# A change to a kernel

A Trainium2 kernel in raw Bass. Each change is traced through the code before it is run; then its result is given, and at the end why.

## The inputs

From the reference program:

~~~python
kernel_name = 'mk_macaron_d1_jaxref_r2_a18db4'
~~~

The reference program's inputs, by name, type and shape:

~~~text
L0_attn_x: float32 [8, 1024, 512]
L0_attn_Wq: float32 [256, 512]
L0_attn_Wk: float32 [256, 512]
L0_attn_Wv: float32 [512, 512]
L0_attn_Wog: float32 [512, 512]
L0_attn_Wi: float32 [8, 512]
L0_attn_bi: float32 [8]
L0_attn_Wf: float32 [8, 512]
L0_attn_bf: float32 [8]
L0_attn_ln_w: float32 [512]
L0_attn_ln_b: float32 [512]
L0_attn_Wout: float32 [512, 512]
L0_ffn_U1: float32 [512, 128]
L0_ffn_V1: float32 [128, 2048]
L0_ffn_b1: float32 [2048]
L0_ffn_U2: float32 [2048, 128]
L0_ffn_V2: float32 [128, 512]
L0_ffn_b2: float32 [512]
~~~

## The kernel

This version passes the check below. Parts that the changes do not touch are left out, as marked.

~~~python
from contextlib import ExitStack
import concourse.bass as bass
from concourse import mybir
P = 128
F32 = mybir.dt.float32
F32R = mybir.dt.float32r
ALU = mybir.AluOpType
ACT = mybir.ActivationFunctionType
LN_EPS = 1e-5
CELL_EPS = 1e-6
CAP = 15.0
class At:
    def __init__(self, pair, offset):
        self.pair, self.offset = pair, offset
    def __add__(self, k):
        return At(self.pair, self.offset + k)
    @property
    def parity(self):
        return self.offset % 2
    def count(self, per_step, more=0):
        return self.pair * (2 * per_step) + (self.offset * per_step + more)
    def turn(self):
        return self.pair + self.offset // 2
def as_f32(ap):
    return ap.bitcast(F32)
def ffn_phase(nc, name, x_in, x_out, weights):
    T, D = x_in.shape
    TOK = 512
    TILES = TOK // P
    KD = D // P
    FT = weights["V1"].shape[1] // P
    NB = T // TOK
# ... lines 33 to 42 stand in the diff
    with ExitStack() as ctx:
        def sb(label, shape, dt=F32):
            return ctx.enter_context(nc.sbuf_tensor(f"{name}_{label}", shape, dt))
        def sem(label):
            return ctx.enter_context(nc.semaphore(f"{name}_{label}"))
        x_ld = sb("x_ld", [P, 2, TILES, D])
        xb = sb("xb", [P, 2, TILES, D])
        xn = sb("xn", [P, TILES, D])
        xt_hi = sb("xt_hi", [P, KD, TOK], F32R)
        xt_lo = sb("xt_lo", [P, KD, TOK], F32R)
# ... lines 53 to 61 left out
        to_bank = [ctx.enter_context(nc.psum_tensor(f"{name}_to{i}", [P, 512], F32)) for i in range(2)]
        p_bank = ctx.enter_context(nc.psum_tensor(f"{name}_pb", [P, TOK], F32))
        q_bank = ctx.enter_context(nc.psum_tensor(f"{name}_qb", [P, TOK], F32))
# ... lines 65 to 67 left out
        xn_done, xb_done = sem("xn_done"), sem("xb_done")
        turned, xt_hi_done, xt_lo_done = sem("turned"), sem("xt_hi_done"), sem("xt_lo_done")
        p_done, p_hi_done, p_lo_done = sem("p_done"), sem("p_hi_done"), sem("p_lo_done")
        h_done, gelu_done, h_hi_done, h_lo_done = sem("h_done"), sem("gelu_done"), sem("h_hi_done"), sem("h_lo_done")
        h_used, q_hi_done, q_lo_done = sem("h_used"), sem("q_hi_done"), sem("q_lo_done")
        o_done, y_done, stored = sem("o_done"), sem("y_done"), sem("stored")
# ... lines 74 to 79 left out
        def steps(eng, front, step):
            front(At(0, 0))
            step(At(0, 0), True, True, True)
            with eng.Fori(0, NB // 2 - 2) as pair:
                for u in (1, 2):
                    step(At(pair, u), False, True, True)
            step(At(0, NB - 3), False, True, True)
            step(At(0, NB - 2), False, True, False)
            step(At(0, NB - 1), False, False, False)
        @block.sync
        def _(sp):
            def load(n):
                sp.dma_start(x_ld[:, n.parity], src_of(n, src)).then_inc(loaded[n.parity], 16)
# ... lines 93 to 112 stand in the diff
            def front(n, first=False):
                pool.wait_ge(stats_done, n.count(TILES, TILES))
                nc.gpsimd.tensor_tensor(veps[:, :], mv[:, :, 1], weights["ln_eps"][:, 0:TILES], ALU.add).then_inc(veps_done, 1)
                pool.wait_ge(veps_done, n.count(1, 1))
                nc.gpsimd.tensor_tensor(rstd[:, :], veps[:, :], minus_half[:, 0:TILES], ALU.pow).then_inc(rstd_done, 1)
                if not first:
                    pool.wait_ge(y_done, (n + -1).count(TILES))
                for j in range(TILES):
                    nc.gpsimd.tensor_tensor(xb[:, n.parity, j], x_ld[:, n.parity, j], b2_half[:, :], ALU.add)\
                        .then_inc(xb_done, 1)
# ... lines 123 to 128 left out
        def _(act):
            def turn(n, k):
                act.wait_ge(turned, n.count(KD, k + 1))
                nc.scalar.activation(xt_hi[:, k], to_bank[k % 2][:, :], ACT.Copy).then_inc(xt_hi_done, 1)
# ... lines 133 to 144 left out
            def step(n, first, ahead, stats_ahead):
# ... lines 146 to 164 left out
        def _(dve):
# ... lines 166 to 177 left out
            def turn(n, k):
                dve.wait_ge(xt_hi_done, n.count(KD, k + 1))
                nc.vector.tensor_tensor(xt_lo[:, k], to_bank[k % 2][:, :], as_f32(xt_hi[:, k]), ALU.subtract)\
                    .then_inc(xt_lo_done, 1)
# ... lines 182 to 184 left out
            def residual(n, j):
                if j == 0:
                    dve.wait_ge(xb_done, n.count(TILES, TILES))
                    dve.wait_ge(stored, n.count(16))
                dve.wait_ge(o_done, n.count(TILES, j + 1))
                nc.vector.tensor_tensor(y_out[:, j], to_bank[j % 2][:, :], xb[:, n.parity, j], ALU.add)\
                    .then_inc(y_done, 1)
            def front(n):
# ... lines 193 to 202 left out
                for i, k in enumerate(MATRICES):
                    dve.wait_ge(w_rounded, i + 1)
                    nc.vector.scalar_tensor_tensor(w[k][1][:, :], weights[k][:, :], 0.5 if k == "V2" else 1.0,
                                                   as_f32(w[k][0][:, :]), ALU.mult, ALU.subtract).then_inc(w_split, 1)
# ... lines 207 to 210 left out
            def step(n, first, ahead, stats_ahead):
                for j in range(FT):
                    moments_of = STATS_AT.index(j - 1) if stats_ahead and j - 1 in STATS_AT else None
                    if moments_of is not None:
                        dve.wait_ge(stats_raw, (n + 2).count(TILES, moments_of + 1))
                    dve.wait_ge(h_hi_done, n.count(FT, j + 1))
                    nc.vector.tensor_tensor(h_lo[:, j % RING], h[:, j % RING], as_f32(h_hi[:, j % RING]), ALU.subtract)\
                        .then_inc(h_lo_done, 1)
                    if moments_of is not None:
                        tile_moments(moments_of)
                    if stats_ahead and j in STATS_AT:
                        tile_stats(n + 2, STATS_AT.index(j))
                    if ahead and 0 <= j - NORM_AT < TILES:
# ... lines 224 to 231 stand in the diff
                dve.wait_ge(q_hi_done, n.count(1, 1))
                nc.vector.tensor_tensor(q_lo[:, :], q_bank[:, :], as_f32(q_hi[:, :]), ALU.subtract).then_inc(q_lo_done, 1)
                if not ahead:
                    for j in range(TILES):
                        residual(n, j)
            steps(dve, front, step)
        @block.tensor
        def _(pe):
# ... lines 240 to 243 left out
            def turn(n, k, first=False):
                if k == 0:
                    pe.wait_ge(xn_done, n.count(TILES, TILES))
                    if not first:
                        pe.wait_ge(y_done, (n + -1).count(TILES))
                if k >= 2:
                    pe.wait_ge(xt_lo_done, n.count(KD, k - 1))
                for j in range(TILES):
                    last = nc.tensor.transpose(to_bank[k % 2][:, j * P:(j + 1) * P], xn[:, j, k * P:(k + 1) * P], ident[:, :])
                last.then_inc(turned, 1)
            def p_product(n):
                pe.wait_ge(p_lo_done, n.count(1))
                for k in range(KD):
                    pe.wait_ge(xt_lo_done, n.count(KD, k + 1))
                    last = product(p_bank[:, :], u1_hi[:, k * P:(k + 1) * P], u1_lo[:, k * P:(k + 1) * P],
# ... lines 259 to 268 left out
            def q_product(n, j):
# ... lines 270 to 273 left out
                last = product(q_bank[:, :], u2_hi[:, r], u2_lo[:, r], h_hi[:, j % RING], h_lo[:, j % RING],
                               j == 0, j == FT - 1)
                last.then_inc(h_used, 1)
            def o_product(n, j, behind_turn):
                if j == 0:
                    pe.wait_ge(q_lo_done, n.count(1, 1))
                if j < 2 and behind_turn:
                    pe.wait_ge(xt_lo_done, (n + 1).count(KD, KD - 1 + j))
                else:
                    pe.wait_ge(y_done, n.count(TILES, j - 1))
                t = slice(j * P, (j + 1) * P)
                product(to_bank[j % 2][:, :], q_hi[:, t], q_lo[:, t], v2_hi[:, :], v2_lo[:, :], True, True)\
                    .then_inc(o_done, 1)
            def front(n):
                for k in range(KD):
                    turn(n, k, first=True)
                pe.wait_ge(w_split, 1)
                p_product(n)
                pe.wait_ge(w_split, len(MATRICES))
            def step(n, first, ahead, stats_ahead):
                for j in range(FT + LAG):
                    if j < FT:
# ... lines 296 to 303 stand in the diff
                        turn(n + 1, TURN_AT.index(j))
                if not ahead:
                    for j in range(TILES):
                        o_product(n, j, False)
            steps(pe, front, step)
def mlstm_phase(nc, x_in, x_out, seq, weights):
    T, D = x_in.shape
    H = 8
    DK, DV = 32, D // H
    DV1 = DV + 1
    C = P
    TOK = 2 * C
    KD = D // P
    G = 2
    HG = H // G
    NS = T // TOK
    GATES = 40
    ROWS = 72
# ... lines 322 to 325 left out
    with ExitStack() as ctx:
# ... lines 327 to 342 left out
        xt_hi, xt_lo = sb("xt_hi", [P, KD, TOK], F32R), sb("xt_lo", [P, KD, TOK], F32R)
# ... lines 344 to 349 left out
        v1 = sb("v1", [P, 2, 2, H, DV1])
        og = sb("og", [P, D])
# ... lines 352 to 362 left out
        state_bd = sb("state_bd", [P, G, HG, DV1])
        den, rden = sb("den", [P, G, HG]), sb("rden", [P, G, HG])
        h, ho = sb("h", [P, D]), sb("ho", [P, D])
        h_stats, h_mv, h_veps, h_rstd = sb("h_stats", [P, 6]), sb("h_mv", [P, 2]), sb("h_veps", [P, 1]), sb("h_rstd", [P, 1])
        hot_hi, hot_lo = sb("hot_hi", [P, KD, C], F32R), sb("hot_lo", [P, KD, C], F32R)
        keep_m, keep_c = sb("keep_m", [H, 1]), sb("keep_c", [P, 1])
        wb = [psum(f"wb{i}", [P, 512]) for i in range(2)]
        gb = psum("gb", [P, 512])
# ... lines 371 to 376 stand in the diff
            d_bc_done e_done wt_done s_done a_done n_done den_step h_done c_mm c_done keep_c_done keep_c_turned bd_done
            h_stats_raw h_stats_done h_veps_done h_rstd_done h_norm_done h_scaled_done ho_done
            hot_mm hot_hi_done hot_lo_done y_mm y_done stored res_loaded q_bd_done"""
        S = {k: sem(k) for k in names.split()}
        ln_loaded = [sem("ln_loaded0"), sem("ln_loaded1")]
        CHAIN = 14
        MADE = 9
        sel_head, sel_part, mask, head_mask = (weights[k] for k in ("sel_head", "sel_part", "mask", "head_mask"))
# ... lines 385 to 398 left out
        def _(sp):
# ... lines 400 to 405 left out
            def step(n, res, ln):
                if ln:
                    sp.wait_ge(S["turned"], (n + 1).count(2, 2))
                    load_ln(n + 3)
                sp.wait_ge(S["y_done"], n.count(2, 2))
                sp.dma_start(part(n, dst), y_out[:, :, :]).then_inc(S["stored"], 16)
                if res:
                    load_res(n + 1)
# ... lines 414 to 425 left out
        def _(pool):
# ... lines 427 to 444 left out
            def spread(n, c):
                if c == 1 and n.parity == 1:
                    pool.wait_ge(S["keep_c_done"], n.turn() + 1)
                for g in range(G):
                    pool.wait_ge(S["c_done"], n.count(4, 2 * c + g + 1))
                    nc.gpsimd.tensor_tensor(state_bd[:, g], state[:, g].unsqueeze(1).broadcast_to([P, HG, DV1]),
                                            head_mask[:, :].unsqueeze(2).broadcast_to([P, HG, DV1]), ALU.mult)\
                        .then_inc(S["bd_done"], 1)
            def h_rstd_of(n, c):
                pool.wait_ge(S["h_stats_done"], n.count(2, c + 1))
                nc.gpsimd.tensor_tensor(h_veps[:, :], h_mv[:, 1:2], weights["cell_eps"][:, 0:1], ALU.add).then_inc(S["h_veps_done"], 1)
                pool.wait_ge(S["h_veps_done"], n.count(2, c + 1))
                nc.gpsimd.tensor_tensor(h_rstd[:, :], h_veps[:, :], minus_half[:, 0:1], ALU.pow).then_inc(S["h_rstd_done"], 1)
            def front(n):
                x_rstd(At(0, 0))
                x_rstd(At(0, 1))
# ... lines 461 to 463 left out
            def step(n, ahead, ln_ahead):
                if ln_ahead:
                    x_rstd(n + 2)
                spread(n, 0)
# ... lines 468 to 475 stand in the diff
        @block.scalar
        def _(act):
            for k in ("gate", "qk", "vo", "out"):
                act.wait_ge(weights["cell_loaded"][k], 16)
                nc.scalar.activation(w[k][0][:, :], staged[:, offsets[k]:offsets[k] + sizes[k]], ACT.Copy)\
                    .then_inc(S["w_rounded"], 1)
# ... lines 482 to 488 stand in the diff
                for i, r in enumerate((0, 32)):
                    nc.scalar.activation(gate[:, i], gb[r:r + H, 0:TOK], ACT.Tanh, bias=weights["gate_bias"][r:r + H, :],
                                         scale=1.0 / CAP).then_inc(S["tanh_done"], 1)
            def q_evac(n):
                act.wait_ge(S["q_mm"], n.count(1, 1))
                nc.scalar.activation(q_s[:, :], wb[0][:, :], ACT.Copy, scale=QK_SCALE).then_inc(S["q_done"], 1)
            def q_spread(n):
                act.wait_ge(S["q_done"], n.count(1, 1))
                act.wait_ge(S["s_done"], n.count(4))
                for j in range(HG):
                    nc.scalar.activation(q_bd[:, :, :, j], q_s[:, :, :].rearrange("p g (c t) -> p g c t", c=2), ACT.Copy,
                                         scale=head_mask[:, j:j + 1]).then_inc(S["q_bd_done"], 1)
            def k_evac(n):
                act.wait_ge(S["k_mm"], n.count(1, 1))
                nc.scalar.activation(k_t[:, n.parity], wb[1][:, :], ACT.Copy).then_inc(S["k_done"], 1)
            def v_evac(n, c):
                act.wait_ge(S["v_mm"], n.count(2, c + 1))
                nc.scalar.activation(v1[:, n.parity, c, :, 0:DV], wb[c][:, :].rearrange("p (h e) -> p h e", e=DV), ACT.Copy)\
                    .then_inc(S["v_done"], 1)
# ... lines 508 to 514 stand in the diff
                act.wait_ge(S["cols_done"], n.count(1, 1))
                nc.scalar.activation(e_last[:, :, :], cols[:, n.parity, :, 64:72], ACT.Exp).then_inc(S["e_cols_done"], 1)
                nc.scalar.activation(e_m[:, n.parity], cols[:, n.parity, :, 32:40], ACT.Exp, scale=-1.0).then_inc(S["e_cols_done"], 1)
            def e_d_evac(n):
                act.wait_ge(S["exp_d_mm"], n.count(1, 1))
                nc.scalar.activation(e_d[:, n.parity], wb[0][:, :], ACT.Exp).then_inc(S["e_d_done"], 1)
            def decay_weights(n, g):
                act.wait_ge(S["e_done"], n.count(4, 2 * g + 2))
                nc.scalar.activation(wt[:, g], wt[:, g], ACT.Exp).then_inc(S["wt_done"], 1)
            def hot_evac(n, c):
                act.wait_ge(S["hot_mm"], n.count(2, c + 1))
                nc.scalar.activation(hot_hi[:, :, :], wb[c][:, :], ACT.Copy).then_inc(S["hot_hi_done"], 1)
            def front(n):
                act.wait_ge(S["made"], MADE)
                turn(n)
                gate_tanh(n)
                q_evac(n)
                k_evac(n)
                v_evac(n, 0)
                e_cols(n)
                og_evac(n, 0)
                e_d_evac(n)
# ... lines 537 to 562 stand in the diff
            def x_stats(n):
                dve.wait_ge(ln_loaded[n.parity], (n.turn() + 1) * 16)
                for j in range(2):
                    nc.vector.bn_stats(stats[:, j], x_ln[:, n.parity, j]).then_inc(S["stats_raw"], 1)
                dve.wait_ge(S["stats_raw"], n.count(2, 2))
            def x_moments(n):
                for j in range(2):
                    nc.vector.bn_aggr(mv[:, j], stats[:, j]).then_inc(S["stats_done"], 1)
            def x_norm(n):
                dve.wait_ge(S["rstd_done"], n.count(1, 1))
                for j in range(2):
                    nc.vector.tensor_scalar(x_ln[:, n.parity, j], x_ln[:, n.parity, j], mv[:, j, 0:1], rstd[:, j:j + 1],
                                            ALU.subtract, ALU.mult).then_inc(S["xn_done"], 1)
            def turn(n):
# ... lines 577 to 583 stand in the diff
                def link(ins):
                    links[0] += 1
                    ins.then_inc(S["chain"], 1)
                    dve.wait_ge(S["chain"], n.count(CHAIN, links[0]))
                f, i, m, m_prev = gate[:, 0], gate[:, 1], m_run[:, 1:TOK + 1], m_run[:, 0:TOK]
                dve.wait_ge(S["tanh_done"], n.count(2, 2))
                link(nc.vector.tensor_scalar(gate[:, :, :], gate[:, :, :], CAP, None, ALU.mult))
                if n.parity == 0:
                    link(nc.vector.tensor_scalar(m_run[:, 0:1], m_run[:, TOK:TOK + 1], keep_m[:, 0:1], None, ALU.mult))
                    nc.vector.tensor_scalar(keep_m[:, :], keep_m[:, :], -1.0, 1.0, ALU.mult, ALU.add).then_inc(S["keep_m_done"], 1)
                    dve.wait_ge(S["keep_m_done"], n.turn() + 1)
# ... lines 595 to 605 left out
                for c in range(2):
                    t = slice(c * C, (c + 1) * C)
                    last = (c + 1) * C - 1
# ... lines 609 to 624 left out
            def q_decayed(n):
                dve.wait_ge(S["e_d_done"], n.count(1, 1))
                dve.wait_ge(S["q_done"], n.count(1, 1))
                nc.vector.tensor_tensor(q_d[:, n.parity], q_s[:, :], e_d[:, n.parity], ALU.mult).then_inc(S["q_d_done"], 1)
            def exponents(n, g):
                dve.wait_ge(S["d_bc_done"], n.count(2, g + 1))
                dve.wait_ge(S["cols_done"], n.count(1, 1))
                for c in range(2):
                    for j in range(HG):
                        r = g * HG + j
                        last = nc.vector.scalar_tensor_tensor(wt[:, g, c, j * C:(j + 1) * C], d_bc[:, j, c * C:(c + 1) * C],
                                                              cols[:, n.parity, c, r:r + 1], mask[:, :], ALU.add, ALU.min)
                    last.then_inc(S["e_done"], 1)
            def attend(n, c, g):
                dve.wait_ge(S["wt_done"], n.count(2, g + 1))
                dve.wait_ge(S["s_done"], n.count(4, 2 * c + g + 1))
                nc.vector.tensor_tensor(a[:, g], s_b[:, :], wt[:, g, c], ALU.mult).then_inc(S["a_done"], 1)
            def normalise(n, c):
                dve.wait_ge(S["n_done"], n.count(2, c + 1))
# ... lines 644 to 646 left out
                nc.vector.scalar_tensor_tensor(den[:, :, :], qn, -1.0, e_m[:, n.parity, c].rearrange("p (g h) -> p g h", g=G),
                                               ALU.mult, ALU.max).then_inc(S["den_step"], 1)
                dve.wait_ge(S["den_step"], n.count(8, 4 * c + 1))
                nc.vector.tensor_tensor(den[:, :, :], qn, den[:, :, :], ALU.max).then_inc(S["den_step"], 1)
                dve.wait_ge(S["den_step"], n.count(8, 4 * c + 2))
                nc.vector.tensor_scalar(den[:, :, :], den[:, :, :], CELL_EPS, None, ALU.add).then_inc(S["den_step"], 1)
                dve.wait_ge(S["den_step"], n.count(8, 4 * c + 3))
                nc.vector.reciprocal(rden[:, :, :], den[:, :, :]).then_inc(S["den_step"], 1)
                dve.wait_ge(S["den_step"], n.count(8, 4 * c + 4))
                nc.vector.tensor_tensor(h[:, :].rearrange("p (g h e) -> p g h e", g=G, e=DV), num[:, :, :, 0:DV],
                                        rden[:, :, :].unsqueeze(3).broadcast_to([P, G, HG, DV]), ALU.mult)\
                    .then_inc(S["h_done"], 1)
            def update_state(n, c):
                dve.wait_ge(S["c_mm"], n.count(2, c + 1))
# ... lines 661 to 667 stand in the diff
                    dve.wait_ge(S["keep_c_turned"], n.turn() + 1)
                    nc.vector.tensor_scalar(state[:, :, :], state[:, :, :], keep_c[:, 0:1], None, ALU.mult).then_inc(S["keep_c_done"], 1)
            def h_statistics(n, c):
                dve.wait_ge(S["h_done"], n.count(2, c + 1))
                nc.vector.bn_stats(h_stats[:, :], h[:, :]).then_inc(S["h_stats_raw"], 1)
                dve.wait_ge(S["h_stats_raw"], n.count(2, c + 1))
            def h_moments():
                nc.vector.bn_aggr(h_mv[:, :], h_stats[:, :]).then_inc(S["h_stats_done"], 1)
            def gated(n, c):
                dve.wait_ge(S["h_rstd_done"], n.count(2, c + 1))
                nc.vector.tensor_scalar(h[:, :], h[:, :], h_mv[:, 0:1], h_rstd[:, 0:1], ALU.subtract, ALU.mult)\
                    .then_inc(S["h_norm_done"], 1)
                dve.wait_ge(S["h_norm_done"], n.count(2, c + 1))
                dve.wait_ge(S["ogw_done"], n.count(4, 2 * c + 2))
                nc.vector.tensor_tensor(h[:, :], h[:, :], ogw[:, n.parity, c], ALU.mult).then_inc(S["h_scaled_done"], 1)
                dve.wait_ge(S["h_scaled_done"], n.count(2, c + 1))
                nc.vector.tensor_tensor(ho[:, :], h[:, :], ogb[:, n.parity, c], ALU.add).then_inc(S["ho_done"], 1)
# ... lines 685 to 688 left out
            def residual(n, c):
                if c == 0:
                    dve.wait_ge(S["res_loaded"], n.count(16, 16))
                    dve.wait_ge(S["stored"], n.count(16))
                dve.wait_ge(S["y_mm"], n.count(2, c + 1))
                nc.vector.tensor_tensor(y_out[:, c], wb[c][:, :], x_res[:, c], ALU.add).then_inc(S["y_done"], 1)
            def front(n):
# ... lines 696 to 700 left out
                for i, k in enumerate(("gate", "qk", "vo", "out")):
                    dve.wait_ge(S["w_rounded"], i + 1)
                    nc.vector.tensor_tensor(w[k][1][:, :], staged[:, offsets[k]:offsets[k] + sizes[k]], as_f32(w[k][0][:, :]),
                                            ALU.subtract).then_inc(S["w_split"], 1)
                    if k == "gate":
                        turn(n)
                        dve.wait_ge(S["made"], MADE)
                        gate_chain(n)
                        x_norm(At(0, 1))
# ... lines 710 to 750 stand in the diff
        @block.tensor
        def _(pe):
            def product(out, pairs):
                for i, (w_hi, w_lo, m_hi, m_lo) in enumerate(pairs):
                    nc.tensor.matmul(out, w_hi, m_hi, start=(i == 0), stop=False)
# ... lines 756 to 772 stand in the diff
                pe.wait_ge(S["xt_lo_done"], n.count(2, 2))
                pe.wait_ge(S["cols_done"], n.count(1))
                cols_of = [slice(k * GATES, (k + 1) * GATES) for k in range(KD)]
                product(gb[0:GATES, 0:TOK], [(w["gate"][0][:, s], w["gate"][1][:, s], xt_hi[:, k], xt_lo[:, k])
                                             for k, s in enumerate(cols_of)]).then_inc(S["gates_done"], 1)
            def qk_part(bank, n, base):
                for g in range(G):
                    at = [slice(k * 2 * G * P + base + g * P, k * 2 * G * P + base + (g + 1) * P) for k in range(KD)]
                    last = product(bank[:, g * TOK:(g + 1) * TOK],
                                   [(w["qk"][0][:, s], w["qk"][1][:, s], xt_hi[:, k], xt_lo[:, k]) for k, s in enumerate(at)])
                return last
            def q_proj(n):
                qk_part(wb[0], n, 0).then_inc(S["q_mm"], 1)
            def k_proj(n):
                qk_part(wb[1], n, G * P).then_inc(S["k_mm"], 1)
            def vo_part(bank, c, base):
                t = slice(c * C, (c + 1) * C)
                at = [slice(k * 2 * D + base, k * 2 * D + base + D) for k in range(KD)]
                return product(bank[:, :], [(xt_hi[:, k, t], xt_lo[:, k, t], w["vo"][0][:, s], w["vo"][1][:, s])
                                            for k, s in enumerate(at)])
# ... lines 793 to 799 stand in the diff
                    last = nc.tensor.transpose(gb[:, 256 + c * ROWS:256 + (c + 1) * ROWS], rows[0:ROWS, c * C:(c + 1) * C],
                                               ident[0:ROWS, 0:ROWS])
                last.then_inc(S["rows_turned"], 1)
            def turn_k(n):
                pe.wait_ge(S["k_done"], n.count(1, 1))
                pe.wait_ge(S["v_done"], n.count(2, 1))
                for c in range(2):
                    for g in range(G):
                        last = nc.tensor.transpose(wb[0][:, c * 256 + g * P:c * 256 + (g + 1) * P],
                                                   k_t[:, n.parity, g, c * C:(c + 1) * C], ident[:, :])
                last.then_inc(S["kt_mm"], 1)
            def spread_d(n):
                pe.wait_ge(S["k_w_done"], n.count(2, 2))
                for g in range(G):
                    last = nc.tensor.matmul(wb[0][:, g * TOK:(g + 1) * TOK], sel_part[:, g * P:(g + 1) * P],
                                            d_split[:, n.parity], start=True, stop=True)
                last.then_inc(S["exp_d_mm"], 1)
            def broadcast_d(n, g):
                pe.wait_ge(S["e_done"], n.count(4, 2 * g))
                for j in range(HG):
                    r = g * HG + j
                    last = nc.tensor.matmul(d_bc[:, j], sel_head[:, r * P:(r + 1) * P], d_split[:, n.parity], start=True, stop=True)
                last.then_inc(S["d_bc_done"], 1)
            def scores(n, c, g):
                pe.wait_ge(S["a_done"], n.count(4, 2 * c + g))
                pe.wait_ge(S["q_bd_done"], n.count(HG, HG))
                last = nc.tensor.matmul(s_b[:, :], k_t[:, n.parity, g, c * C:(c + 1) * C],
                                        q_bd[:, g, c].rearrange("p h t -> p (h t)"), start=True, stop=True)
                last.then_inc(S["s_done"], 1)
            def numerator(n, c):
                pe.wait_ge(S["h_done"], n.count(2, c))
                pe.wait_ge(S["q_d_done"], n.count(1, 1))
                for g in range(G):
                    pe.wait_ge(S["bd_done"], n.count(4, 2 * c))
                    nc.tensor.matmul(n_b[:, g, 0:HG * DV1], q_d[:, n.parity, g, c * C:(c + 1) * C],
                                     state_bd[:, g].rearrange("p h e -> p (h e)"), start=True, stop=False)
                    pe.wait_ge(S["a_done"], n.count(4, 2 * c + g + 1))
                    for j in range(HG):
                        last = nc.tensor.matmul(n_b[:, g, j * DV1:(j + 1) * DV1], a[:, g, j * C:(j + 1) * C],
                                                v1[:, n.parity, c, g * HG + j], start=False, stop=(j == HG - 1))
                last.then_inc(S["n_done"], 1)
            def state_product(n, c):
# ... lines 842 to 848 stand in the diff
            def turn_h(n, c):
                pe.wait_ge(S["ho_done"], n.count(2, c + 1))
                for k in range(KD):
                    last = nc.tensor.transpose(wb[c][:, k * P:(k + 1) * P], ho[:, k * P:(k + 1) * P], ident[:, :])
                last.then_inc(S["hot_mm"], 1)
            def out_proj(n, c):
                pe.wait_ge(S["hot_lo_done"], n.count(2, c + 1))
# ... lines 856 to 862 stand in the diff
                q_proj(n)
                k_proj(n)
                pe.wait_ge(S["q_done"], n.count(1, 1))
                v_proj(n, 0)
                turn_rows(n)
                turn_k(n)
                og_proj(n, 0)
# ... lines 870 to 930 stand in the diff
                   ident, mask, sel_head, sel_part, head_mask, out):
    Bs, seq, D = x.shape
    x0 = x.rearrange("b s d -> (b s) d")
    y = out.rearrange("b s d -> (b s) d")
    x1 = nc.dram_tensor("x_after_ffn1", [Bs * seq, D], F32, kind="Internal").ap()
    x2 = nc.dram_tensor("x_after_cell", [Bs * seq, D], F32, kind="Internal").ap()
# ... lines 937 to 1001 left out
def kernel(**inputs):
# ... lines 1003 to 1007 left out
    D = x.shape[2]
# ... lines 1009 to 1049 left out
~~~

## The check

Each version is built for the chip and then run in the instruction-level simulator with its race detector on. The run must end, and the outputs must be finite and agree with the reference within bounds. A version can fail by a data race, a semaphore race, a deadlock, NaN or inf, wrong values, a read of memory that it has not written, or a refusal by the build. The simulator fills memory that was never written with NaN and refuses most reads of bytes that still belong to an earlier tile.

## Change 1, to the kernel above

~~~diff
--- before.py
+++ after.py
@@ -33,10 +33,10 @@
     RING = 4
     LAG = 3
     NORM_AT = 5
-    TURN_AT = (11, 12, 14, 15)
-    STATS_AT = (9, 10, 11, 14)
+    TURN_AT = (10, 12, 13, 15)
+    STATS_AT = (9, 10, 11, 13)
     P_BEFORE = 14
-    O_AT = 1
+    O_AT = (1, 2, 4, 6)
     assert NB % 2 == 0 and NB >= 6 and FT == 16 and KD == 4
     src = x_in.rearrange("(n p j) d -> n p j d", p=P, j=TILES)
     dst = x_out.rearrange("(n p j) d -> n p j d", p=P, j=TILES)
@@ -93,20 +93,23 @@
             def src_of(n, view):
                 i = n.pair * 2 + n.offset
                 return view[bass.ds(i, 1)].rearrange("a p j d -> (a p) j d")
-            def step(n, ahead):
-                if ahead:
-                    sp.wait_ge(xn_done, n.count(TILES, TILES))
-                    sp.wait_ge(xb_done, n.count(TILES, TILES))
-                    load(n + 2)
+            def load_behind(n):
+                sp.wait_ge(xn_done, n.count(TILES, TILES))
+                sp.wait_ge(xb_done, n.count(TILES, TILES))
+                load(n + 2)
+            def store(n):
                 sp.wait_ge(y_done, n.count(TILES, TILES))
                 sp.dma_start(src_of(n, dst), y_out[:, :, :]).then_inc(stored, 16)
             load(At(0, 0))
             load(At(0, 1))
-            with sp.Fori(0, NB // 2 - 1) as pair:
+            load_behind(At(0, 0))
+            load_behind(At(0, 1))
+            with sp.Fori(0, NB // 2 - 2) as pair:
                 for u in range(2):
-                    step(At(pair, u), True)
-            step(At(0, NB - 2), False)
-            step(At(0, NB - 1), False)
+                    store(At(pair, u))
+                    load_behind(At(pair, u + 2))
+            for n in range(NB - 4, NB):
+                store(At(0, n))
             sp.wait_ge(stored, 16 * NB)
         @block.gpsimd
         def _(pool):
@@ -224,8 +227,8 @@
                         tile_norm(n + 1, j - NORM_AT)
                     if ahead and j - 1 in TURN_AT:
                         turn(n + 1, TURN_AT.index(j - 1))
-                    if not first and 0 <= j - O_AT < TILES:
-                        residual(n + -1, j - O_AT)
+                    if not first and j in O_AT:
+                        residual(n + -1, O_AT.index(j))
                 if ahead:
                     turn(n + 1, KD - 1)
                     p_evac(n + 1)
@@ -296,8 +299,8 @@
                         h_product(n, j)
                     if ahead and j - LAG == P_BEFORE:
                         p_product(n + 1)
-                    if not first and 0 <= j - O_AT < TILES:
-                        o_product(n + -1, j - O_AT, True)
+                    if not first and j in O_AT:
+                        o_product(n + -1, O_AT.index(j), True)
                     if j >= LAG:
                         q_product(n, j - LAG)
                     if ahead and j in TURN_AT:
@@ -371,6 +374,10 @@
         d_bc = psum("d_bc", [P, HG, TOK])
         s_b = psum("s_b", [P, 512])
         n_b = psum("n_b", [P, G, 512])
+        og_bank = (wb[1], s_b)
+        new_part = slice(HG * DV1, HG * DV1 + DV1)
+        def xt_bank(b):
+            return d_bc[:, 2 * b:2 * b + 2].rearrange("p h t -> p (h t)")
         names = """w_rounded w_split made stats_raw stats_done veps_done rstd_done xn_done turned xt_hi_done xt_lo_done
             gates_done tanh_done chain keep_m_done rows_turned cols_done e_cols_done exp_d_mm e_d_done
             q_mm q_done k_mm k_done v_mm v_done og_mm og_tanh_done og_done ogw_done kt_mm k_w_done q_d_done
@@ -468,8 +475,8 @@
                 h_rstd_of(n, 0)
                 if ahead:
                     out_gate(n + 1, 0)
+                h_rstd_of(n, 1)
                 spread(n, 1)
-                h_rstd_of(n, 1)
                 if ahead:
                     out_gate(n + 1, 1)
             steps(pool, front, step)
@@ -482,7 +489,7 @@
             def turn(n):
                 for b in range(2):
                     act.wait_ge(S["turned"], n.count(2, b + 1))
-                    nc.scalar.activation(xt_hi[:, 2 * b:2 * b + 2], wb[b][:, :], ACT.Copy).then_inc(S["xt_hi_done"], 1)
+                    nc.scalar.activation(xt_hi[:, 2 * b:2 * b + 2], xt_bank(b), ACT.Copy).then_inc(S["xt_hi_done"], 1)
             def gate_tanh(n):
                 act.wait_ge(S["gates_done"], n.count(1, 1))
                 act.wait_ge(S["chain"], n.count(CHAIN))
@@ -508,7 +515,7 @@
             def og_evac(n, c):
                 act.wait_ge(S["og_mm"], n.count(2, c + 1))
                 act.wait_ge(S["ogw_done"], n.count(4, 2 * c))
-                nc.scalar.activation(og[:, :], wb[1 - c][:, :], ACT.Tanh, scale=0.5).then_inc(S["og_tanh_done"], 1)
+                nc.scalar.activation(og[:, :], og_bank[c][:, :], ACT.Tanh, scale=0.5).then_inc(S["og_tanh_done"], 1)
                 act.wait_ge(S["og_tanh_done"], n.count(2, c + 1))
                 nc.scalar.activation(og[:, :], og[:, :], ACT.Copy, scale=0.5, bias=0.5).then_inc(S["og_done"], 1)
             def e_cols(n):
@@ -537,26 +544,29 @@
                 q_spread(n)
                 v_evac(n, 1)
                 og_evac(n, 1)
+                turn(n + 1)
+                gate_tanh(n + 1)
             def step(n, ahead, ln_ahead):
                 decay_weights(n, 0)
                 if ahead:
-                    turn(n + 1)
-                    gate_tanh(n + 1)
+                    q_evac(n + 1)
                 decay_weights(n, 1)
                 if ahead:
-                    q_evac(n + 1)
                     k_evac(n + 1)
                     v_evac(n + 1, 0)
                     e_cols(n + 1)
                     og_evac(n + 1, 0)
                     e_d_evac(n + 1)
+                    v_evac(n + 1, 1)
+                    q_spread(n + 1)
                 hot_evac(n, 0)
                 if ahead:
-                    q_spread(n + 1)
-                    v_evac(n + 1, 1)
+                    og_evac(n + 1, 1)
+                if ln_ahead:
+                    turn(n + 2)
                 hot_evac(n, 1)
-                if ahead:
-                    og_evac(n + 1, 1)
+                if ln_ahead:
+                    gate_tanh(n + 2)
             steps(act, front, step)
         @block.vector
         def _(dve):
@@ -577,7 +587,7 @@
                 for b in range(2):
                     dve.wait_ge(S["xt_hi_done"], n.count(2, b + 1))
                     ks = slice(2 * b, 2 * b + 2)
-                    nc.vector.tensor_tensor(xt_lo[:, ks], wb[b][:, :], as_f32(xt_hi[:, ks]), ALU.subtract)\
+                    nc.vector.tensor_tensor(xt_lo[:, ks], xt_bank(b), as_f32(xt_hi[:, ks]), ALU.subtract)\
                         .then_inc(S["xt_lo_done"], 1)
             def gate_chain(n):
                 links = [0]
@@ -661,7 +671,7 @@
                 for g in range(G):
                     last = (c + 1) * C - 1
                     nc.vector.scalar_tensor_tensor(state[:, g], state[:, g], e_d[:, n.parity, g, last:last + 1],
-                                                   wb[1][:, g * DV1:(g + 1) * DV1], ALU.mult, ALU.add).then_inc(S["c_done"], 1)
+                                                   n_b[:, g, new_part], ALU.mult, ALU.add).then_inc(S["c_done"], 1)
                 if c == 1 and n.parity == 1:
                     dve.wait_ge(S["c_done"], n.count(4, 4))
                     nc.vector.tensor_scalar(keep_c[:, :], keep_c[:, :], -1.0, 1.0, ALU.mult, ALU.add).then_inc(S["keep_c_turned"], 1)
@@ -710,41 +720,42 @@
                 cols_evac(n)
                 k_weighted(n)
                 q_decayed(n)
+                turn(n + 1)
             def step(n, ahead, ln_ahead):
                 exponents(n, 0)
-                if ahead:
-                    turn(n + 1)
                 exponents(n, 1)
                 attend(n, 0, 0)
-                if ahead:
-                    gate_chain(n + 1)
+                if ln_ahead:
+                    x_stats(n + 2)
                 attend(n, 0, 1)
                 if ln_ahead:
-                    x_stats(n + 2)
+                    x_moments(n + 2)
+                if ahead:
+                    gate_chain(n + 1)
                 normalise(n, 0)
-                if ln_ahead:
-                    x_moments(n + 2)
                 update_state(n, 0)
+                attend(n, 1, 0)
                 if ahead:
                     cols_evac(n + 1)
                 h_statistics(n, 0)
                 if ahead:
                     k_weighted(n + 1)
                 h_moments()
-                attend(n, 1, 0)
+                attend(n, 1, 1)
+                gated(n, 0)
                 if ln_ahead:
                     x_norm(n + 2)
-                gated(n, 0)
-                attend(n, 1, 1)
                 normalise(n, 1)
+                h_statistics(n, 1)
                 update_state(n, 1)
-                h_statistics(n, 1)
+                h_moments()
                 hot_evac(n, 0)
-                h_moments()
+                if ahead:
+                    q_decayed(n + 1)
                 gated(n, 1)
+                if ln_ahead:
+                    turn(n + 2)
                 residual(n, 0)
-                if ahead:
-                    q_decayed(n + 1)
                 hot_evac(n, 1)
                 residual(n, 1)
             steps(dve, front, step)
@@ -756,17 +767,12 @@
                     nc.tensor.matmul(out, w_lo, m_hi, start=False, stop=False)
                     last = nc.tensor.matmul(out, w_hi, m_lo, start=False, stop=(i == len(pairs) - 1))
                 return last
-            def turn(n, first=False):
+            def turn(n):
                 pe.wait_ge(S["xn_done"], n.count(2, 2))
                 for b in range(2):
-                    if not first:
-                        if b == 0:
-                            pe.wait_ge(S["og_tanh_done"], n.count(2))
-                        else:
-                            pe.wait_ge(S["y_done"], (n + -1).count(2))
                     for k in (2 * b, 2 * b + 1):
                         for j in range(2):
-                            last = nc.tensor.transpose(wb[b][:, (k % 2) * TOK + j * P:(k % 2) * TOK + (j + 1) * P],
+                            last = nc.tensor.transpose(d_bc[:, k, j * P:(j + 1) * P],
                                                        x_ln[:, n.parity, j, k * P:(k + 1) * P], ident[:, :])
                     last.then_inc(S["turned"], 1)
             def gates(n):
@@ -793,7 +799,7 @@
             def v_proj(n, c):
                 vo_part(wb[c], c, 0).then_inc(S["v_mm"], 1)
             def og_proj(n, c):
-                vo_part(wb[1 - c], c, D).then_inc(S["og_mm"], 1)
+                vo_part(og_bank[c], c, D).then_inc(S["og_mm"], 1)
             def turn_rows(n):
                 pe.wait_ge(S["chain"], n.count(CHAIN, CHAIN))
                 for c in range(2):
@@ -842,7 +848,7 @@
                 for g in range(G):
                     for j in range(HG):
                         r = g * HG + j
-                        last = nc.tensor.matmul(wb[1][j * DK:(j + 1) * DK, g * DV1:(g + 1) * DV1],
+                        last = nc.tensor.matmul(n_b[j * DK:(j + 1) * DK, g, new_part],
                                                 k_w[:, n.parity, c, r * DK:(r + 1) * DK], v1[:, n.parity, c, r],
                                                 start=True, stop=True)
                 last.then_inc(S["c_mm"], 1)
@@ -856,7 +862,7 @@
                 product(wb[c][:, :], [(hot_hi[:, k], hot_lo[:, k], w["out"][0][:, k * D:(k + 1) * D], w["out"][1][:, k * D:(k + 1) * D])
                                       for k in range(KD)]).then_inc(S["y_mm"], 1)
             def front(n):
-                turn(n, first=True)
+                turn(n)
                 pe.wait_ge(S["w_split"], 1)
                 gates(n)
                 pe.wait_ge(S["w_split"], 3)
@@ -870,61 +876,63 @@
                 spread_d(n)
                 pe.wait_ge(S["og_tanh_done"], n.count(2, 1))
                 v_proj(n, 1)
-                pe.wait_ge(S["e_d_done"], n.count(1, 1))
                 og_proj(n, 1)
+                turn(n + 1)
+                gates(n + 1)
                 pe.wait_ge(S["w_split"], 4)
             def step(n, ahead, ln_ahead):
                 f = n + 1
+                if ahead:
+                    pe.wait_ge(S["xt_lo_done"], f.count(2, 2))
                 broadcast_d(n, 0)
                 if ahead:
-                    turn(f)
-                    gates(f)
+                    if n.offset:
+                        pe.wait_ge(S["y_done"], n.count(2, -1))
+                    pe.wait_ge(S["e_d_done"], n.count(1, 1))
+                    q_proj(f)
                 broadcast_d(n, 1)
-                if ahead:
-                    q_proj(f)
+                pe.wait_ge(S["og_tanh_done"], n.count(2, 2))
                 scores(n, 0, 0)
                 if ahead:
+                    pe.wait_ge(S["y_done"], n.count(2))
+                    pe.wait_ge(S["v_done"], n.count(2, 2))
                     k_proj(f)
                 scores(n, 0, 1)
                 if ahead:
                     pe.wait_ge(S["q_done"], f.count(1, 1))
                     v_proj(f, 0)
                 numerator(n, 0)
-                if ahead:
+                state_product(n, 0)
+                scores(n, 1, 0)
+                if ahead:
+                    turn_rows(f)
+                    turn_k(f)
                     pe.wait_ge(S["k_done"], f.count(1, 1))
+                    og_proj(f, 0)
+                scores(n, 1, 1)
+                if ahead:
+                    spread_d(f)
+                    pe.wait_ge(S["og_tanh_done"], f.count(2, 1))
+                    v_proj(f, 1)
+                numerator(n, 1)
+                state_product(n, 1)
+                if ahead:
+                    pe.wait_ge(S["e_d_done"], f.count(1, 1))
+                else:
+                    pe.wait_ge(S["y_done"], n.count(2, -1))
+                turn_h(n, 0)
+                if ln_ahead:
+                    turn(n + 2)
+                if ahead:
+                    og_proj(f, 1)
+                out_proj(n, 0)
+                if ahead:
+                    pe.wait_ge(S["v_done"], f.count(2, 2))
                 else:
                     pe.wait_ge(S["y_done"], n.count(2))
-                state_product(n, 0)
-                if ahead:
-                    turn_rows(f)
-                    turn_k(f)
-                    pe.wait_ge(S["c_done"], n.count(4, 2))
-                    og_proj(f, 0)
-                scores(n, 1, 0)
-                if ahead:
-                    spread_d(f)
-                scores(n, 1, 1)
-                numerator(n, 1)
-                if ahead:
-                    pe.wait_ge(S["og_tanh_done"], f.count(2, 1))
-                else:
-                    pe.wait_ge(S["c_done"], n.count(4, 2))
-                state_product(n, 1)
-                if ahead:
-                    pe.wait_ge(S["e_d_done"], f.count(1, 1))
-                else:
-                    pe.wait_ge(S["og_tanh_done"], n.count(2, 2))
-                turn_h(n, 0)
-                pe.wait_ge(S["c_done"], n.count(4, 4))
-                if ahead:
-                    v_proj(f, 1)
-                out_proj(n, 0)
-                if ahead:
-                    pe.wait_ge(S["v_done"], f.count(2, 2))
                 turn_h(n, 1)
-                if ahead:
-                    pe.wait_ge(S["y_done"], n.count(2, 1))
-                    og_proj(f, 1)
+                if ln_ahead:
+                    gates(n + 2)
                 out_proj(n, 1)
             steps(pe, front, step)
 def macaron_kernel(nc, x, wqk, wvo, wgate, wout, gate_bias, ln_w, ln_b, u1, v1, b1, u2, v2, b2,
~~~

### Trace

1. The hunks, in order.
- FFN constants: `TURN_AT`, `STATS_AT`, `O_AT` retimed; touches `to_bank`, `xt_hi/lo`, `mv`.
- FFN sync queue: split into `load_behind` and `store`; `x_ld`, `loaded`, `stored`.
- FFN VectorE and TensorE steps: `residual` and `o_product` at j = 1, 2, 4, 6.
- mLSTM names: `og_bank = (wb[1], s_b)`, `new_part`, `xt_bank` over `d_bc`.
- Pool: `h_rstd_of(n, 1)` before `spread(n, 1)`; `state_bd`, `bd_done`.
- ScalarE and VectorE `turn` read `d_bc`; `og_evac` reads `og_bank`; steps reordered.
- `update_state` and `state_product` use `n_b[:, g, new_part]`.
- TensorE `turn` writes `d_bc` and loses its two waits; front and step reordered.

2. FFN sync queue. Blocks 0 to 3 load before the loop. Trip `pair` stores 2·pair+u and loads 2·pair+u+4, ending at block NB−1. The tail stores NB−4 to NB−1, so `stored` reaches 16·NB. `load_behind(m)` overwrites parity m only after `xn_done` and `xb_done` of m. Does `load_behind(n+2)`, placed after `store(n)`, block? It needs `xn_done` of n+2, made in step n+1 at j = 5..8, and `xb_done` of n+2, whose pool wait is `y_done` through block n. Neither needs `store(n+1)`. Block n+4 is first needed by `tile_stats` in step n+2 at j = 9. No cycle forms.

3. FFN `to_bank`. `o_product` j = 2 waits `y_done` count 1 more than the block's base, produced by the residual at VectorE j = 1; tile 3 waits for the residual at j = 2. `turn(n+1, 0)` at TensorE j = 10 waits `xn_done` of n+1, incremented at VectorE j = 5..8. The last increment, at j = 8, follows the residuals at j = 4 and 6 in VectorE's queue, so both banks have been read. `mv` is rewritten from j = 10, after `tile_norm` ends at j = 8. The ScalarE FFN step (lines 146 to 164) is left out.

4. Shapes in mLSTM. D = 512, DV1 = 65, HG = 4, so `new_part` is columns 260:325 of 512. `xt_bank(b)` covers 2 × 256 fp32, one bank. `update_state` has one PSUM tensor input, `n_b`. No allocation is added.

5. `d_bc`, writers `turn` and `broadcast_d`. `broadcast_d(n, 0)` follows `turn(n+1)`; the wait `xt_lo_done` at `f.count(2, 2)` covers VectorE's read, which itself waited `xt_hi_done` for ScalarE's. In the last step nothing wrote `d_bc` since the previous guarded broadcast. `turn(n+2)` must follow `exponents(n, 1)`: its `xn_done` wait is met by `x_norm(n+2)`, later in VectorE's queue, and `scores(n, 1, 1)` waited `a_done`. In the front, does `turn(1)` overwrite block 0's transposes early? `gates(0)` already waited `xt_lo_done` ≥ 2. This closes.

6. `xt_hi` rewrite. ScalarE `turn(n+2)` waits `turned` only. TensorE issues `turn_h(n, 0)`, then `turn(n+2)`, then `og_proj(f, 1)`. `og_proj` calls `vo_part`, which reads `xt_hi[:, k, t]` and `xt_lo[:, k, t]`. `xt_hi` and `xt_lo` are `[P, KD, TOK]`, with no parity axis. So `og_proj(n+1, 1)` reads block n+1's transposes after `turned` for block n+2 has already been incremented.

7. What holds ScalarE back? Its step runs `hot_evac(n, 0)`, `og_evac(n + 1, 1)`, `turn(n + 2)`. `og_evac(n+1, 1)` waits `og_mm` at `n.count(2, c + 1)`, for step 0 the value 4, incremented by the last matmul of `og_proj(1, 1)`. The Trainium skill, "PSUM — Partial Sum Buffer", states that matmuls complete in program order and ScalarE's queue is FIFO. The write of `xt_hi` therefore follows every read by `og_proj`. VectorE's `xt_lo` write waits `xt_hi_done`. The suspicion of step 6 closes; the front has `og_evac(n, 1)` before `turn(n + 1)` too.

8. `s_b` as `og_bank[1]`. `og_proj(f, 1)` follows `numerator(n, 1)`, which waited `a_done` ≥ 4n+4, the last `attend` read. `scores(n, 0, 0)` is preceded by `og_tanh_done` ≥ 2n+2. Both directions are guarded.

9. `n_b`, two groups per bank. `state_product(n, c)` follows `numerator(n, c)` with `start=True` into the same bank g. The numerator's group is finished, and `first_mm` clears bits only, so columns 0:260 survive. Who reads that bank meanwhile? `normalise(n, c)` waits only `n_done`, incremented by the numerator's last matmul. TensorE then runs `state_product` into `n_b[:, g, 260:325]`, while VectorE reads `num` and `qn` from `n_b` (views defined in left-out lines 644 to 646; `n_b` is the numerator's only output). The same skill page states that a TensorE write and a VectorE read of one bank × quadrant collide even at disjoint columns. The writes cover all four quadrants (j·32).

10. Could a wait in `state_product` close this? Its opening lines are left out and are not among the diff's changes. The hunk begins at line 842 with `for g in range(G):`, and line 841 is the `def`; so the function has no wait at all. In the step, `numerator(n, 0)` is followed directly by `state_product(n, 0)`, and the old waits (`k_done`, `y_done`) moved or went. The first sentence here is corrected: nothing is hidden. For n = 0: `n_done` becomes 1, VectorE's `normalise(0, 0)` reads banks of `n_b`, and eight matmuls write the same banks with no `h_done` wait. Neither side waits on the other. This holds in every step and chunk.

11. The reverse direction. `numerator(n, 1)` writes `n_b` after `bd_done` ≥ 4n+2, which follows `c_done` through `spread(n, 0)`, so `update_state(n, 0)`'s reads are over. `numerator(n+1, 0)` waits for `spread(n, 1)` likewise.

12. `wb` and `gb`. `q_proj(f)` waits `y_done` ≥ 2n−1 (residual on `wb[0]`) and `e_d_done`; `k_proj(f)` waits `y_done` ≥ 2n and `v_done`. `if n.offset` is skipped at offset 0; whether loop trips use offset 0 depends on the left-out `steps`. `turn_h(n, 0)` waits `e_d_done` of f, `turn_h(n, 1)` `v_done` of f. `gates(n+2)` waits `cols_done` through n+1. `turn_rows(f)` waits `chain`, behind `tanh_done`.

13. Cycles. `gate_chain(1)` needs `gate_tanh(1)`, done in the front. ScalarE `q_spread(n+1)` needs `s_done` ≥ 4n+4, issued before `spread_d(f)`. Pool `h_rstd_of(n, 1)` needs `h_moments`, which follows `update_state(n, 1)`, needing only `c_mm`. `og_evac(n+1, 1)` needs `ogw_done` from `out_gate(n+1, 0)`, behind `og_evac(n+1, 0)`. No cycle appears.

14. Weighing. The FFN changes, `d_bc`, `xt_hi` and `s_b` close on printed waits. The unordered pair of steps 9 and 10 exists on every schedule, from step 0 of mLSTM; the bytes are disjoint, so only a bank-level check catches it, and values would otherwise be right. The forecast is a PSUM bank conflict between `state_product` and `normalise` on `n_b`.

Verdict before the run: it fails with a data race (chance of passing: 17 in 100).

### Result

The version failed with a data race.

~~~text
PsumBankConflict: PSUM bank conflict (core 0): DVE READ(cell_n_b) and the earlier PE WRITE(cell_n_b) both use PSUM bank 6, partitions 0-31, and nothing orders them: the earlier instruction is PE instruction #2401 and engine DVE is only synchronized with PE instructions through #2400.
Prior Instruction I-4668 :  PE Matmult out=[dt.float32@cell_n_b_set+260:[[1024, 32], [1, 65]]] in=[dt.float32@cell_v1_set:[[2080, 128], [1, 65]], dt.float32@cell_k_w_set:[[1024, 128], [1, 32]]] start_tensor_calc=True stop_tensor_calc=True tile_size=(128, 32) tile_position=(0, 0) 
Current Instruction I-3499 : DVE TensorScalarPtr wait:S[cell_e_cols_done]>=2 out=[dt.float32@cell_den_set:[[8, 128], [1, 8]]] in=[dt.float32@cell_n_b_set+64:[[1024, 128], [512, 2], [65, 4]], -1, dt.float32@cell_e_m_set:[[32, 128], [1, 8]]] op0=AluOpType.mult reverse0=False op1=AluOpType.max reverse1=False apply_transpose=False is_tensor_scalar_addr=False is_scalar_tensor_tensor=True is_tensor_tensor_scan=False negate_second_output=False  update:S[cell_den_step]++1
~~~

## Trying a fix

Steps 9 and 10 found it: the write at `cell_n_b_set+260`, PE #2401, is `state_product` into `new_part`; the read at +64 is `normalise` on `qn`, in bank 6. TensorE must wait for `h_done`, incremented by `normalise`'s last read, before either chunk's product.

~~~diff
--- before.py
+++ after.py
@@ -846,4 +846,5 @@
                 last.then_inc(S["n_done"], 1)
             def state_product(n, c):
+                pe.wait_ge(S["h_done"], n.count(2, c + 1))
                 for g in range(G):
                     for j in range(HG):
~~~

`h_done` at 2n+c+1 puts every `n_b` read of `normalise(n, c)` before the product, and `bd_done` already guards the next numerator. The new risk is a cycle: `normalise(n, 0)` sits behind `gate_chain(n + 1)`, whose tanh was issued a step earlier, and `normalise(n, 1)` behind `gated(n, 0)` and `x_norm(n + 2)`. Neither printed path needs a later TensorE product. Left-out waits or another race that the first one hid remain possible, but passing is more likely. Chance of passing: 85 in 100.

The patched version passed the check.

The run confirms that the wait on `h_done` orders the two engines and closes no cycle; a chip run was not made. The patch is a cure. It gives up the overlap of `state_product` with `normalise`, and TensorE's later work in the step waits too. In `numerator`, the wait at `n.count(2, c)` is now implied by the previous `state_product` and could go; that removal was not tested.

## Why change 1 failed

The rule comes from the Trainium skill, "PSUM — Partial Sum Buffer": a TensorE write and a VectorE read of one bank × quadrant collide even at disjoint columns. Before the change `state_product` wrote `wb[1]`, a bank `normalise` never reads.

A chip would be harmed when the two overlap: `PSUM_COLLISION`, status 1004, and mostly wrong data for the reader (not run).

The trace in hindsight. The forecast before the run was right, and steps 9 and 10 decided it. The read at +64 also confirms the `qn` view that step 9 inferred from left-out lines.

Step 13 is false in "needing only `c_mm`": for `c == 1 and n.parity == 1`, `update_state` also waits `c_done` at 4n+4 and `keep_c_turned`, both raised by VectorE itself, so no cycle follows. Step 10 opened with "Its opening lines are left out" and corrected itself; the function had no wait. Step 9 is false in "waits only `n_done`": I-3499 also carries `wait:S[cell_e_cols_done]>=2`. ScalarE's `e_cols` raises that semaphore, and the message shows that it does not order VectorE past PE #2400.

Step 14 is too strong where it says that the FFN changes close on printed waits, since step 3 leaves the ScalarE FFN step open. Its "values would otherwise be right" does not hold on a chip where the two accesses overlap. Steps 3, 12 and 13 rested on left-out lines (FFN ScalarE step, `steps`, `out_gate`). The patched version keeps the FFN changes, `if n.offset` and the new orders of steps as they were and passes, so the check found no fault in them.

To carry over. When a matmul output moves into spare columns of a PSUM bank that ScalarE or VectorE reads or writes, check that waits, direct or through a third engine, put each such access to that bank × quadrant either before the new matmul or after it; disjoint columns do not separate them.
